# A change to a kernel

A Trainium2 kernel in raw Bass. Each change is traced through the code before it is run; then its result is given, and at the end why.

## The inputs

The reference program's inputs, by name, type and shape:

~~~text
L0_attn_x: float32 [16, 512, 128]
L0_attn_W_kv: float32 [128, 32]
L0_attn_g_kv: float32 [32]
L0_attn_W_kdec: float32 [32, 128]
L0_attn_W_vdec: float32 [32, 128]
L0_attn_W_q: float32 [128, 64]
L0_attn_W_qdec: float32 [64, 128]
L0_attn_W_krope: float32 [128, 512]
L0_attn_W_qrope: float32 [64, 512]
L0_attn_W_o: float32 [128, 128]
L0_ffn_router_w: float32 [16, 128]
L0_ffn_correction_bias: float32 [16]
L0_ffn_gate_w: float32 [16, 128, 32]
L0_ffn_up_w: float32 [16, 128, 32]
L0_ffn_down_w: float32 [16, 32, 128]
L0_ffn_shared_gate_w: float32 [256, 128]
L0_ffn_shared_up_w: float32 [256, 128]
L0_ffn_shared_down_w: float32 [128, 256]
~~~

## The kernel

This version passes the check below. Parts that the changes do not touch are left out, as marked.

~~~python
import concourse.bass as bass
from concourse import mybir
from contextlib import ExitStack
B, T, C = 16, 512, 128
NH, HD, RD = 16, 8, 32
FD = HD + RD
QR, KR = 64, 32
E, NG, HE = 16, 4, 32
EG = E // NG
TOPG, TOPK = 2, 4
HS = 256
P = 128
NT = T // P
RMS_EPS, LN_EPS = 1e-6, 1e-5
BH = P // FD
FR = BH * FD
SLOTS = (2 * NH + BH - 1) // BH * BH
FB = SLOTS // BH
HG = 4
GROUPS = NH // HG
PAIRS = NH // 2
SCALE = 1.0 / float(FD) ** 0.5
HIDDEN = -1e30
SLOT = 32
VW = HD + 1
PS = 5
MAX_STEPS = (((0, 3, 0),), ((0, 2, 0), (0, 0, 384)), ((1, 3, 0),), ((1, 2, 0), (1, 0, 384)),
             ((0, 1, 0), (1, 1, 256)))
EXP_STEPS = (((0, 0, 0),), ((0, 1, 0), (0, 3, 384)), ((1, 0, 0),), ((1, 1, 0), (1, 3, 384)),
             ((0, 2, 0), (1, 2, 256)))
SB = PS * PAIRS
SHARES = ((0, 3), (3, 6), (6, 8))
PARTS = 3
FT = 3
AHEAD = 13
def steady_steps():
    at = [[] for _ in range(SB)]
    def put(step, *item):
        at[step].append(item)
    put(10, "load_x", 2, 0, 0)
    put(0, "load_residual", -1, 0, 0)
    for n in range(2 * PARTS):
        put(n // 2, "stack", 0, 2, n)
        put(18 + n // 2, "stack", 1, 0, n)
        put(30 + n, "stack", 1, 1, n)
    put(19, "turn_x", 2, 0, 0)
    put(20, "latents", 2, 0, 0)
    put(4, "values", 0, 0, 0)
    for t, (d, k, q, c, f) in enumerate(((2, 22, 24, 4, (5, 6, 8)), (2, 26, 28, 5, (9, 10, 11)),
                                         (2, 33, 38, 7, (12, 13, 14)), (1, 10, 11, 12, (15, 16, 17)))):
        put(k, "k_rope", d, t, 0)
        put(q, "q_rope", d, t, 0)
        put(c, "contents", 1, t, 0)
        for n in range(3):
            put(f[n], "features", 1, t, n)
    for g in range(GROUPS):
        put((10 * g + 13) % SB, "pv", 0 if 10 * g + 13 < SB else -1, g, 0)
        put((10 * g + 15) % SB, "turn", 0 if 10 * g + 15 < SB else -1, g, 0)
        put((10 * g - 3) % SB, "rows", 0 if g else 1, g, 0)
    put(6, "turn_heads", -1, 0, 0)
    put(8, "project_out", -1, 0, 0)
    put(10, "x1", -1, 0, 0)
    put(28, "turn_x1", -1, 0, 0)
    put(30, "logits", -1, 0, 0)
    for n in range(7):
        put(n, "route", -2, n, 0)
    steps = []
    for n in range(SB):
        m = n + AHEAD
        steps.append(("max", m // SB, m % SB // PS, m % PS))
        steps += at[n]
        steps.append(("exp", 0, n // PS, n % PS))
    return steps
STEADY = steady_steps()
PHASES = {"before2": (2,), "before": (1, 2), "first": (0, 1, 2), "second": (-1, 0, 1, 2), "steady": (-2, -1, 0, 1, 2),
          "last2": (-2, -1, 0, 1), "last": (-2, -1, 0), "after": (-2, -1), "after2": (-2,)}
ITEMS = {phase: [item for item in STEADY if item[1] in batches] for phase, batches in PHASES.items()}
SCRATCH = ("turn_x", "latents", "k_rope", "q_rope", "contents", "features", "turn_heads",
           "project_out", "turn_x1", "logits")
SCRATCH_BANKS = (2, 3)
def scratch_uses(b, phase):
    def uses(p):
        return [item for item in ITEMS[p] if item[0] in SCRATCH]
    start = 0
    for p in PHASES:
        if p == phase:
            if p == "steady":
                start = len(uses(p)) // 2 * (b - 2) + start
            break
        start += len(uses(p)) // 2 * (B - 4 if p == "steady" else 1)
    return {"start": start} | {item: (n % 2, start + (n // 2 + 1)) for n, item in enumerate(uses(phase))}
MAX_BANKS = (0, 1, 6)
MAX_FREE = {m % 3: m + 1 - SB for m in range(SB - 3, SB)}
SCRATCH_END = sum(sum(item[0] in SCRATCH for item in ITEMS[p]) // 2 * (B - 4 if p == "steady" else 1) for p in PHASES)
def slots_of(n, i, share):
    u0, u1 = SHARES[share]
    heads = [h for h in range(2 * u0, 2 * u1) if (n * NH + h) % BH == i]
    return heads[0], heads[-1] + 1, (n * NH + heads[0]) // BH, (n * NH + heads[-1]) // BH + 1
STACKED = 16 * PARTS * BH
FE = E * HE
FH = FE + HS
HB = FH // P
ROUTED = FE // P
def chunk_items():
    items = []
    for n, block in enumerate([*range(ROUTED, HB), *range(ROUTED)]):
        items.append(("hidden", n, block))
        if n >= HB - NT:
            items.append(("down", n - (HB - NT), 0))
        if n == 3:
            items.append(("split", 0, 0))
    items += [("weights", 0, 0), ("norm", 0, 0)]
    return items
CHUNK_ITEMS = chunk_items()
def count_of(c):
    return c // 2 + 1
def after(engine, semaphore, value):
    if not isinstance(value, int) or value > 0:
        engine.wait_ge(semaphore, value)
def mla_moe_kernel(nc, x, w_qkv, w_kvdec, g_kv, w_qdec, w_krope, w_qrope, w_o, router, bias,
                   gate, up, down, sgate, sup, sdown, cos, sin, out, x1_dram, x1t_dram, cw_dram):
    f32, f32r, bf16 = mybir.dt.float32, mybir.dt.float32r, mybir.dt.bfloat16
    ALU, ACT, AX = mybir.AluOpType, mybir.ActivationFunctionType, mybir.AxisListType
    ctx = ExitStack()
    def sb(name, shape, dt=f32):
        return ctx.enter_context(nc.sbuf_tensor(name, shape, dt))
    def sem(name):
        return ctx.enter_context(nc.semaphore(name))
    with ctx:
# ... lines 130 to 141 left out
        ident = sb("ident", [P, P])
# ... lines 143 to 158 left out
        ks = sb("ks", [P, NH, T], f32r)
# ... lines 160 to 163 left out
        nm = sb("nm", [P, 2, NT, HG])
        rows = sb("rows", [HG, 1, 2, T], f32r)
        ot = sb("ot", [P, T])
        rs = sb("rs", [P, NT, HG])
        on = sb("on", [P, NT, NH, HD])
        st6 = sb("st6", [P, NT, 6])
        mv = sb("mv", [P, NT, 2])
        ve = sb("ve", [P, NT])
        rstd = sb("rstd", [P, NT])
        x1 = sb("x1", [P, NT, C])
# ... lines 174 to 185 left out
        wsum = sb("wsum", [P, 2, NT])
        wkvd = probs[:, 0, 0, :]
        psum = ctx.enter_context(nc.psum_tensor("psum", [P, 8, T], f32))
        s_w = sem("weights_loaded")
        s_zero = sem("pool_zeroed")
        s_const = sem("constants_made")
        CONSTS = 9
        s_x = sem("x_loaded")
        s_xr = sem("residual_loaded")
        s_made = [sem(f"scratch{k}_made") for k in range(2)]
        s_read = [sem(f"scratch{k}_read") for k in range(2)]
        s_qct = sem("latents_copied")
        s_ms = sem("mean_square_ready")
# ... lines 199 to 202 left out
        s_hi = sem("high_parts_ready")
        s_stk = [[sem(f"{x}_stacked{n}") for n in range(len(SHARES))] for x in "kq"]
        s_mx = sem("max_scores_made")
        s_mxr = sem("maxima_taken")
# ... lines 207 to 228 left out
        s_keptw = sem("expert_weights_stored")
# ... lines 230 to 232 left out
        def view(size):
            taken[0] += size
            return arena[:, taken[0] - size:taken[0]]
# ... lines 236 to 244 left out
        zd = [v[:, :, :].rearrange("p h d -> p (h d)").rearrange("p (n d) -> p n d", n=NT) for v in turned]
        yd = [v[:, :, :] for v in (xn, x1)]
# ... lines 247 to 271 left out
        s_rd = sem("chunk_rstd_ready")
        s_od = sem("chunk_normalised")
        s_out = [sem(f"chunk_stored{q}") for q in range(2)]
# ... lines 275 to 277 left out
        def _(sp):
# ... lines 279 to 285 left out
            def attend(b, phase):
                use = scratch_uses(b, phase)
                for item in ITEMS[phase]:
                    kind, d, u, k = item
                    c = b + d
                    if kind == "load_x":
                        after(sp, s_qct, c)
                        sp.dma_start(xn[:, :, :], x[c].rearrange("(n p) d -> p n d", p=P)).then_inc(s_x, 16)
                    elif kind == "load_residual":
                        after(sp, s_x1, NT * c)
                        sp.dma_start(xr[:, :, :], x[c].rearrange("(n p) d -> p n d", p=P)).then_inc(s_xr, 16)
                    elif kind == "stack":
                        if k == 0:
                            if u == 0:
                                n, made = use[("features", 1, NT - 1, 2)]
                                after(sp, s_read[n], made)
                            after(sp, s_exp, SB * (c - 1) + PS * SHARES[u][1])
                        n, part = k // PARTS, k % PARTS
                        stack, source = ((ks, (hi, lo, hi)), (qs, (hi, hi, lo)))[n]
                        for i in range(BH):
                            h0, h1, f0, f1 = slots_of(n, i, u)
                            sp.dma_start(stack[part * FD:part * FD + FD, h0:h1:BH, :].bitcast(f32),
                                         source[part][i * FD:i * FD + FD, f0:f1, :].bitcast(f32)).then_inc(s_stk[n][u], 16)
                    elif kind == "rows":
                        for n, ready in enumerate((s_mh, s_ml)):
                            after(sp, ready, GROUPS * c + u + 1)
                            sp.dma_start(qs[3 * FD + n:3 * FD + n + 1, HG * u:HG * u + HG, :].bitcast(f32),
                                         rows[:, 0, n, :].bitcast(f32)).then_inc(s_row[u], 16)
                    elif kind == "turn_x1":
                        after(sp, s_x1, NT * c + NT)
                        sp.dma_start(x1_dram[c].rearrange("(n p) d -> p n d", p=P), x1[:, :, :]).then_inc(s_kept, 16)
                    elif kind == "logits":
                        n, made = use[("turn_x1", -1, 0, 0)]
                        after(sp, s_read[n], made)
                        sp.dma_start(x1t_dram[c], x1t[:, :]).then_inc(s_keptt, 16)
                    elif kind == "route" and u == 6:
                        after(sp, s_cw, c + 1)
                        sp.dma_start(cw_dram[c], cw[:, :, :].rearrange("p n e -> p (n e)")).then_inc(s_keptw, 16)
            attend(-2, "before2")
            attend(-1, "before")
            attend(0, "first")
            attend(1, "second")
            attend(2, "steady")
            with sp.Fori(3, B - 2) as b:
                attend(b, "steady")
# ... lines 331 to 336 left out
            sp.wait_ge(s_keptt, 16 * (B - 1))
            sp.wait_ge(s_keptw, 16 * (B - 2))
            def chunk(c, q):
                if not isinstance(c, int) or c + 1 < B:
                    after(sp, s_u, HB * c)
                    after(sp, s_ct, c)
                    sp.dma_start(xdt[1 - q], x1t_dram[c + 1]).then_inc(s_dxt[1 - q], 16)
                    sp.dma_start(cwd[1 - q].rearrange("p n e -> p (n e)"), cw_dram[c + 1]).then_inc(s_dxt[1 - q], 16)
                    after(sp, s_zd, c)
                    sp.dma_start(xd[1 - q], x1_dram[c + 1].rearrange("(n p) d -> p n d", p=P)).then_inc(s_dx[1 - q], 16)
                if not isinstance(c, int) or c >= 1:
                    after(sp, s_od, NT * c)
                    sp.dma_start(out[c - 1].rearrange("(n p) d -> p n d", p=P), yd[1 - q]).then_inc(s_out[1 - q], 16)
            chunk(-1, 1)
            attend(B, "after")
            attend(B + 1, "after2")
            sp.wait_ge(s_kept, 16 * B)
            sp.wait_ge(s_keptt, 16 * B)
            sp.wait_ge(s_keptw, 16 * B)
            sp.wait_ge(s_pv, GROUPS * B)
            for dst, src, n in ((wdn[:, 0:FE], down, ROUTED), (wdn[:, FE:], sdown, HB - ROUTED)):
                sp.dma_start(dst.rearrange("p (k c) -> p k c", c=C), src.rearrange("(k p) c -> p k c", p=P)).then_inc(s_wd, 16)
            chunk(0, 0)
            chunk(1, 1)
            chunk(2, 0)
            chunk(3, 1)
            with sp.Fori(2, B // 2 - 1) as i:
                chunk(2 * i, 0)
                chunk(2 * i + 1, 1)
            chunk(B - 2, 0)
            chunk(B - 1, 1)
            chunk(B, 0)
            for q in range(2):
                sp.wait_ge(s_out[q], 16 * (B // 2))
        @block.gpsimd
        def _(pool):
            pool.memset(ident[:, :], 0.0).then_inc(s_zero, 1)
            pool.memset(identb[:, :], 0.0).then_inc(s_zero, 1)
            pool.memset(maskb[:, :], 0.0).then_inc(s_zero, 1)
            pool.memset(lower[:, :, :], 0.0).then_inc(s_zero, 1)
            pool.memset(feat[:, :, 2 * NH:, :], 0.0).then_inc(s_zero, 1)
            pool.memset(ones[:, :], 1.0).then_inc(s_const, 1)
            pool.memset(mhalf[:, :], -0.5).then_inc(s_const, 1)
            pool.wait_ge(s_zero, 5)
            for m in (ident, identb):
                pool.affine_select(out=m[:, :], in_=m[:, :], compare_op=ALU.not_equal, fill=1.0, base=0,
                                   pattern=[[-1, P]], channel_multiplier=1).then_inc(s_const, 1)
            pool.affine_select(out=maskb[:, :], in_=maskb[:, :], compare_op=ALU.is_ge, fill=HIDDEN, base=0,
                               pattern=[[-1, P]], channel_multiplier=1).then_inc(s_const, 1)
            pool.affine_select(out=lower[:, :, :], in_=lower[:, :, :], compare_op=ALU.is_ge, fill=1.0, base=0,
                               pattern=[[-1, E], [1, E]], channel_multiplier=0).then_inc(s_const, 1)
            def attend(b, phase):
                use = scratch_uses(b, phase)
                for item in ITEMS[phase]:
                    kind, d, u, k = item
                    c = b + d
                    if kind == "contents":
                        if u == 0:
                            after(pool, s_va, c)
                        after(pool, s_ms, NT * c + u + 1)
                        pool.tensor_tensor(out=rr[:, u:u + 1], in0=ms[:, u:u + 1], in1=mhalf[:, 0:1],
                                           op=ALU.pow).then_inc(s_rr, 1)
                    elif kind in ("k_rope", "q_rope"):
                        n = kind == "q_rope"
                        bank, made = use[item]
                        after(pool, s_read[bank], made)
                        rope = feat[:, u % FT, NH * n:NH * n + NH, HD:]
                        pool.tensor_tensor(out=rope, in0=rope, in1=turned[n][:, :, :], op=ALU.add).then_inc(s_rope, 1)
                    elif kind == "values":
                        after(pool, s_pv, GROUPS * c)
                        after(pool, s_vn, NT * c + NT)
                        pool.tensor_tensor(out=va[:, :, 0:NH * VW].rearrange("p n (h d) -> p n h d", h=NH)[:, :, :, 0:HD],
                                           in0=vn[:, :, :, :], in1=rr[:, :].unsqueeze(2).unsqueeze(3).to_broadcast([P, NT, NH, HD]),
                                           op=ALU.mult).then_inc(s_va, 1)
                    elif kind == "exp" and k == PS - 1:
                        after(pool, s_msk, 3 * (PAIRS * c + u))
                        after(pool, s_exp, PS * (PAIRS * c + u) + PS)
                        pool.tensor_tensor(out=tick[:, 1:2], in0=mhalf[:, 0:1], in1=mhalf[:, 0:1], op=ALU.add)
                        at = probs[:, (u // 2) % 2, :, :]
                        s = PS * (u % 2)
                        for part in (at[:, s:s + 4, 0:P], at[:, s + 1:s + 4:2, 3 * P:4 * P],
                                     at[:, s + 4, :].rearrange("p (a c) -> p a c", a=2)[:, :, 0:P]):
                            pool.affine_select(out=part, in_=part, compare_op=ALU.is_ge, fill=0.0, base=0,
                                               pattern=[[0, part.shape[1]], [1, P]],
                                               channel_multiplier=-1).then_inc(s_msk, 1)
                    elif kind == "route" and 2 <= u < 6:
                        n = NT * c + u - 2
                        after(pool, s_compared, n + 1)
                        pool.tensor_tensor(out=equal[:, :, :], in0=equal[:, :, :], in1=lower[:, :, :],
                                           op=ALU.mult).then_inc(s_pool, 1)
                        after(pool, s_pool, n + 1)
                        pool.tensor_tensor(out=above[:, :, :], in0=above[:, :, :], in1=equal[:, :, :],
                                           op=ALU.add).then_inc(s_above, 1)
                    elif kind == "x1":
                        after(pool, s_var, c + 1)
                        pool.tensor_tensor(out=rstd[:, :], in0=ve[:, :], in1=mhalf[:, :], op=ALU.pow).then_inc(s_rstd, 1)
            attend(-2, "before2")
            attend(-1, "before")
            attend(0, "first")
            attend(1, "second")
            attend(2, "steady")
            with pool.Fori(3, B - 2) as b:
                attend(b, "steady")
            attend(B - 2, "last2")
            attend(B - 1, "last")
            attend(B, "after")
            attend(B + 1, "after2")
            pool.wait_ge(s_pv, GROUPS * B)
            pool.memset(picks, 1.0).then_inc(s_pick, 1)
            pool.wait_ge(s_pick, 1)
            pool.affine_select(out=picks, in_=picks, compare_op=ALU.is_ge, fill=0.0, base=0,
                               pattern=[[1, FE]], channel_multiplier=-HE).then_inc(s_pick, 1)
            pool.wait_ge(s_pick, 2)
            pool.affine_select(out=picks, in_=picks, compare_op=ALU.is_ge, fill=0.0, base=HE - 1,
                               pattern=[[-1, FE]], channel_multiplier=HE).then_inc(s_pick, 1)
            def chunk(c, q):
                if not isinstance(c, int) or c >= 1:
                    after(pool, s_vd, c)
                    pool.tensor_tensor(out=rstd[:, :], in0=ve[:, :], in1=mhalf[:, :], op=ALU.pow).then_inc(s_rd, 1)
            chunk(0, 0)
            chunk(1, 1)
            chunk(2, 0)
            chunk(3, 1)
            with pool.Fori(2, B // 2 - 1) as i:
                chunk(2 * i, 0)
                chunk(2 * i + 1, 1)
            chunk(B - 2, 0)
            chunk(B - 1, 1)
            chunk(B, 0)
        @block.scalar
        def _(act):
            act.wait_ge(s_const, CONSTS)
            def attend(b, phase):
                use = scratch_uses(b, phase)
                for item in ITEMS[phase]:
                    kind, d, u, k = item
                    c = b + d
                    if item in use:
                        n, made = use[item]
                        bank = psum[:, SCRATCH_BANKS[n], :]
                    if kind == "turn_x":
                        after(act, s_made[n], made)
                        act.activation(xt[:, :], bank, ACT.Copy).then_inc(s_read[n], 1)
                    elif kind == "latents":
                        after(act, s_made[n], made)
                        act.activation(qct[:, :], bank[0:QR + KR, :], ACT.Copy).then_inc(s_qct, 1)
                        act.activation(sq[:, :], bank[0:QR + KR, :], ACT.Square).then_inc(s_read[n], 1)
                    elif kind == "contents":
                        after(act, s_va, c)
                        after(act, s_rr, NT * c + u + 1)
                        parts = bank[:, 0:3 * P].rearrange("p (n h d) -> p n h d", n=3, h=NH)
                        act.activation(vn[:, u, :, :], parts[:, 2, :, :], ACT.Copy).then_inc(s_vn, 1)
                        act.activation(feat[:, u % FT, NH:2 * NH, 0:HD], parts[:, 0, :, :], ACT.Copy)
                        act.activation(feat[:, u % FT, 0:NH, 0:HD], parts[:, 1, :, :], ACT.Copy,
                                       scale=rr[:, u:u + 1]).then_inc(s_read[n], 1)
                    elif kind == "features":
                        if u == 0:
                            for which, share in (((0, 0), (0, 1), (0, 2)), ((1, 0), (1, 1)), ((1, 2),))[k]:
                                after(act, s_stk[which][share], STACKED * c)
                        after(act, s_made[n], made)
                        f0, f1 = 4 * k, min(4 * k + 4, FB)
                        act.activation(hi[0:FR, f0:f1, u * P:u * P + P],
                                       bank[0:FR, 0:(f1 - f0) * P].rearrange("p (f t) -> p f t", t=P),
                                       ACT.Copy).then_inc(s_hi, 1)
                    elif kind == "exp":
                        m = PS * u + k
                        if m % (2 * PS) == 0:
                            after(act, s_pv, GROUPS * c + u // 2 - 1)
                        after(act, s_st, SB * c + m + 1)
                        act.activation(probs[:, (u // 2) % 2, PS * (u % 2) + k, :], psum[:, 4 + m % 2, :], ACT.Exp,
                                       scale=SCALE).then_inc(s_exp, 1)
                    elif kind == "rows":
                        after(act, s_row[(u - 1) % GROUPS], 32 * c + 32 if u else 32 * c)
                        after(act, s_nmt, GROUPS * c + u + 1)
                        act.activation(rows[:, 0, 0, :], psum[0:HG, 7, :], ACT.Copy).then_inc(s_mh, 1)
                    elif kind == "pv":
                        after(act, s_otr, GROUPS * c + u)
                        after(act, s_pv, GROUPS * c + u + 1)
                        act.activation(ot[:, :], psum[:, 7, :], ACT.Copy).then_inc(s_oc, 1)
                    elif kind == "turn_heads":
                        after(act, s_keptt, 16 * c)
                        after(act, s_made[n], made)
                        act.activation(ont[:, :], bank, ACT.Copy).then_inc(s_read[n], 1)
                    elif kind == "turn_x1":
                        after(act, s_made[n], made)
                        act.activation(x1t[:, :], bank, ACT.Copy).then_inc(s_read[n], 1)
                    elif kind == "logits":
                        after(act, s_cw, c)
                        after(act, s_made[n], made)
                        act.activation(sc[:, :, :], bank[:, 0:NT * E].rearrange("p (n e) -> p n e", n=NT), ACT.Exp,
                                       scale=-1.0).then_inc(s_read[n], 1)
# ... lines 528 to 536 left out
            for stacked in s_stk[0] + s_stk[1]:
                act.wait_ge(stacked, STACKED * B)
            act.wait_ge(s_we, 16 * 4)
            act.activation(w_hi, w_in, ACT.Copy).then_inc(s_wh, 1)
            def chunk(c, q):
                for kind, n, block in CHUNK_ITEMS:
                    if kind == "split" and (not isinstance(c, int) or c + 1 < B):
                        after(act, s_dxt[1 - q], 32 * count_of(c + 1))
                        after(act, s_u, HB * c)
                        act.activation(x_hi[1 - q], xdt[1 - q], ACT.Copy).then_inc(s_xh, 1)
                    elif kind == "weights" and (not isinstance(c, int) or c + 1 < B):
                        after(act, s_ct, c + 2)
                        act.activation(cw_hi[1 - q], psum[0:E, 4, :], ACT.Copy).then_inc(s_ch, 1)
                    elif kind == "hidden" and (not isinstance(c, int) or 0 <= c < B):
                        after(act, s_hu, HB * c + n - 1)
                        after(act, s_g, HB * c + n + 1)
                        act.activation(act_out[n % 2], psum[:, n % 2, :], ACT.Silu).then_inc(s_act, 1)
            chunk(-1, 1)
            attend(B, "after")
            attend(B + 1, "after2")
            act.wait_ge(s_pick, 3)
            act.activation(picks_r, picks, ACT.Copy).then_inc(s_wh, 1)
# ... lines 559 to 562 left out
            with act.Fori(2, B // 2 - 1) as i:
                chunk(2 * i, 0)
                chunk(2 * i + 1, 1)
            chunk(B - 2, 0)
            chunk(B - 1, 1)
            chunk(B, 0)
        @block.vector
        def _(dve):
            dve.memset(ks[96:P, :, :].bitcast(f32), 1.0).then_inc(s_const, 1)
            dve.memset(va[:, :, :], 1.0).then_inc(s_const, 1)
            dve.wait_ge(s_w, 16 * 11)
            dve.tensor_scalar(wkvg[QR:QR + KR, :], wkvd[QR:QR + KR, 0:2 * P], gkv[QR:QR + KR, 0:1], None,
                              ALU.mult).then_inc(s_const, 1)
            LINKS = {-2: 19, -1: 2}
            def attend(b, phase):
                use = scratch_uses(b, phase)
                linked = {-2: 0, -1: 0}
                def link(ins, d):
                    linked[d] += 1
                    ins.then_inc(s_dve[d], 1)
                    after(dve, s_dve[d], LINKS[d] * (b + d) + linked[d])
                for item in ITEMS[phase]:
# ... lines 585 to 589 left out
                    if kind in ("k_rope", "q_rope"):
# ... lines 591 to 594 left out
                        H = RD // 2
# ... lines 596 to 638 left out
                    elif kind == "project_out":
# ... lines 640 to 650 left out
                        link(a, -1)
                        dve.tensor_scalar(ve[:, :].unsqueeze(2), mv[:, :, 1:2], LN_EPS, None, ALU.add).then_inc(s_var, 1)
                    elif kind == "x1":
                        after(dve, s_rstd, c + 1)
# ... lines 655 to 727 left out
            DLINKS = 2
            def chunk(c, q):
                def link(ins, n):
                    ins.then_inc(s_dvd, 1)
                    after(dve, s_dvd, DLINKS * (c - 1) + n)
                for kind, n, block in CHUNK_ITEMS:
                    if kind == "split" and (not isinstance(c, int) or c + 1 < B):
                        after(dve, s_xh, c + 2)
                        dve.tensor_tensor(x_lo[1 - q], xdt[1 - q], x_hi[1 - q].bitcast(f32), ALU.subtract).then_inc(s_xl, 1)
                    elif kind == "weights" and (not isinstance(c, int) or c + 1 < B):
                        after(dve, s_ch, c + 2)
                        dve.tensor_tensor(cw_lo[1 - q], psum[0:E, 4, :], cw_hi[1 - q].bitcast(f32),
                                          ALU.subtract).then_inc(s_cl, 1)
                    elif kind == "hidden" and (not isinstance(c, int) or 0 <= c < B):
                        after(dve, s_act, HB * c + n + 1)
                        after(dve, s_u, HB * c + n + 1)
                        h = hid[q][block]
                        dve.tensor_tensor(h, psum[:, 2 + n % 2, :], act_out[n % 2], ALU.mult).then_inc(s_hu, 1)
                        if block < ROUTED:
                            after(dve, s_hu, HB * c + n + 1)
                            after(dve, s_cb, ROUTED * c + block + 1)
                            dve.tensor_tensor(h, psum[:, 4 + block % 2, :], h, ALU.mult).then_inc(s_hid, 1)
                    elif kind == "norm" and (not isinstance(c, int) or c >= 1):
                        after(dve, s_dx[1 - q], 16 * count_of(c - 1))
                        after(dve, s_dn, NT * c)
                        dve.tensor_tensor(zd[1 - q], psum[:, 6 + 1 - q, :].rearrange("p (n d) -> p n d", n=NT), xd[1 - q],
                                          ALU.add).then_inc(s_zd, 1)
                        after(dve, s_zd, c)
                        for t in range(NT):
                            a = dve.bn_stats(st6[:, t, :], zd[1 - q][:, t, :])
                        link(a, 1)
                        dve.tensor_copy(tick[:, 0:1], mhalf[:, 0:1])
                        for t in range(NT):
                            a = dve.bn_aggr(mv[:, t, :], st6[:, t, :])
                        link(a, 2)
                        dve.tensor_scalar(ve[:, :].unsqueeze(2), mv[:, :, 1:2], LN_EPS, None, ALU.add).then_inc(s_vd, 1)
                        after(dve, s_out[1 - q], 16 * (count_of(c - 1) - 1))
                        after(dve, s_rd, c)
                        for t in range(NT):
                            dve.tensor_scalar(yd[1 - q][:, t, :], zd[1 - q][:, t, :], mv[:, t, 0:1], rstd[:, t:t + 1],
                                              ALU.subtract, ALU.mult).then_inc(s_od, 1)
            chunk(-1, 1)
            attend(B, "after")
            attend(B + 1, "after2")
            chunk(0, 0)
            chunk(1, 1)
            chunk(2, 0)
            chunk(3, 1)
            with dve.Fori(2, B // 2 - 1) as i:
                chunk(2 * i, 0)
                chunk(2 * i + 1, 1)
            chunk(B - 2, 0)
            chunk(B - 1, 1)
            chunk(B, 0)
        @block.tensor
        def _(pe):
            pe.wait_ge(s_w, 16 * 11)
            pe.wait_ge(s_const, CONSTS)
            def attend(b, phase):
                use = scratch_uses(b, phase)
                def wait_use(item):
                    after(pe, s_read[use[item][0]], use[item][1])
                for item in ITEMS[phase]:
# ... lines 791 to 793 left out
                    if item in use:
                        n, made = use[item]
                        bank = psum[:, SCRATCH_BANKS[n], :]
                        after(pe, s_read[n], made - 1)
                    if kind == "turn_x":
# ... lines 799 to 802 left out
                    elif kind == "latents":
                        wait_use(("turn_x", d, 0, 0))
                        pe.matmul(bank[0:QR + KR, :], wqkv[:, :], xt[:, :], start=True, stop=True).then_inc(s_made[n], 1)
                    elif kind == "k_rope":
                        pe.matmul(bank, xt[:, at], wkr[:, :], start=True, stop=True).then_inc(s_made[n], 1)
                    elif kind == "q_rope":
                        if u == 0:
                            wait_use(("latents", 2, 0, 0))
                        pe.matmul(bank, qct[0:QR, at], wqr[:, :], start=True, stop=True).then_inc(s_made[n], 1)
                    elif kind == "contents":
                        pe.matmul(bank[:, 0:P], qct[0:QR, at], wqd[:, :], start=True, stop=True)
                        pe.matmul(bank[:, P:3 * P], qct[QR:QR + KR, at], wkvg[QR:QR + KR, :], start=True, stop=True)
                        pe.matmul(bank[:, 3 * P:3 * P + 1], sq[QR:QR + KR, at], ones[QR:QR + KR, :],
                                  start=True, stop=True).then_inc(s_made[n], 1)
                    elif kind == "features":
                        if k == 0:
# ... lines 819 to 825 left out
                    elif kind == "max":
                        m = PS * u + k
                        if (u in (u0 for u0, _ in SHARES)) and k == 0:
                            share = [u0 for u0, _ in SHARES].index(u)
                            for stacked in s_stk:
                                after(pe, stacked[share], STACKED * c + STACKED)
                        after(pe, s_mxr, SB * c + (m - 2 if m >= 3 else MAX_FREE[m]))
                        for i, qt, c0 in MAX_STEPS[k]:
                            w = (qt + 1) * P
                            dst = psum[:, MAX_BANKS[m % 3], c0:c0 + w]
                            pe.matmul(dst, qs[0:3 * FD, 2 * u + i, qt * P:qt * P + P],
                                      ks[0:3 * FD, 2 * u + i, 0:w], start=True, stop=False)
                            a = pe.matmul(dst[:, w - P:w], identb[:, :], maskb[:, :], start=False, stop=True)
                        a.then_inc(s_mx, 1)
                    elif kind == "rows":
                        after(pe, s_mxr, SB * c + 2 * PS * (u + 1))
                        after(pe, s_ml, GROUPS * c + u)
                        after(pe, s_on, GROUPS * c + u - 1)
                        for qt in range(NT):
                            a = pe.matmul(psum[0:HG, 7, qt * P:qt * P + P], nm[:, u % 2, qt, :], ident[:, :],
                                          start=True, stop=True)
                        a.then_inc(s_nmt, 1)
                    elif kind == "exp":
                        m = PS * u + k
                        if m % (2 * PS) == 0:
                            after(pe, s_row[u // 2], 32 * c + 32)
                        after(pe, s_exp, SB * c + m - 1)
                        for i, kt, c0 in EXP_STEPS[k]:
                            h = 2 * u + i
                            w = T - kt * P
                            a = pe.matmul(psum[:, 4 + m % 2, c0:c0 + w], ks[0:3 * FD + 2, h, kt * P:kt * P + P],
                                          qs[0:3 * FD + 2, h, kt * P:T], start=True, stop=True)
                        a.then_inc(s_st, 1)
                    elif kind == "pv":
                        if u == 0:
                            after(pe, s_va, c + 1)
# ... lines 862 to 884 left out
                    elif kind == "project_out":
                        wait_use(("turn_heads", d, 0, 0))
                        for t in range(NT):
                            a = pe.matmul(bank[:, t * P:t * P + P], ont[:, t * P:t * P + P], wo[:, :], start=True, stop=True)
# ... lines 889 to 894 left out
                    elif kind == "logits":
                        wait_use(("turn_x1", d, 0, 0))
                        for t in range(NT):
                            a = pe.matmul(bank[:, t * E:t * E + E], x1t[:, t * P:t * P + P], rw[:, :], start=True, stop=True)
# ... lines 899 to 907 left out
            attend(B - 1, "last")
            pe.wait_ge(s_mxr, SB * B)
            pe.wait_ge(s_exp, SB * B)
            def split_product(dst, cols, q):
                which, at = cols // T, slice(cols % T, cols % T + P)
                pe.matmul(dst, w_hi[:, which, at], x_hi[q], start=True, stop=False)
                pe.matmul(dst, w_hi[:, which, at], x_lo[q], start=False, stop=False)
                return pe.matmul(dst, w_lo[:, which, at], x_hi[q], start=False, stop=True)
            def chunk(c, q):
                for kind, n, block in CHUNK_ITEMS:
                    if kind == "weights" and (not isinstance(c, int) or c + 1 < B):
                        after(pe, s_dxt[1 - q], 32 * count_of(c + 1))
                        after(pe, s_hid, ROUTED * c + ROUTED - 1)
                        for t in range(NT):
                            a = pe.transpose(psum[0:E, 4, t * P:t * P + P], cwd[1 - q][:, t, :], ident[:, :])
                        a.then_inc(s_ct, 1)
                    elif kind == "hidden" and (not isinstance(c, int) or 0 <= c < B):
                        if n == 0:
                            after(pe, s_xl, c + 1)
                        at = block * P if block < ROUTED else 2 * T + (block - ROUTED) * P
                        step = T if block < ROUTED else HS
                        after(pe, s_act, HB * c + n - 1)
                        split_product(psum[:, n % 2, :], at, q).then_inc(s_g, 1)
                        after(pe, s_hu, HB * c + n - 1)
                        split_product(psum[:, 2 + n % 2, :], at + step, q).then_inc(s_u, 1)
                        if block < ROUTED:
                            if block == 0:
                                after(pe, s_cl, c + 1)
                            after(pe, s_hid, ROUTED * c + block - 1)
                            cols = slice(block * P, block * P + P)
                            dst = psum[:, 4 + block % 2, :]
                            pe.matmul(dst, picks_r[:, cols], cw_hi[q], start=True, stop=False)
                            pe.matmul(dst, picks_r[:, cols], cw_lo[q], start=False, stop=True).then_inc(s_cb, 1)
                    elif kind == "down" and (not isinstance(c, int) or c >= 1):
                        if n == 0:
                            after(pe, s_wd, 32)
                            after(pe, s_hu, HB * c)
                            after(pe, s_hid, ROUTED * c)
                            after(pe, s_zd, c - 2)
                        for k in range(HB):
                            a = pe.matmul(psum[:, 6 + 1 - q, n * P:n * P + P], hid[1 - q][k][:, n * P:n * P + P],
                                          wdn[:, k * C:k * C + C], start=k == 0, stop=k == HB - 1)
                        a.then_inc(s_dn, 1)
            chunk(-1, 1)
            attend(B, "after")
            attend(B + 1, "after2")
            pe.wait_ge(s_on, GROUPS * B)
            for n in range(2):
# ... lines 956 to 962 left out
            with pe.Fori(2, B // 2 - 1) as i:
                chunk(2 * i, 0)
                chunk(2 * i + 1, 1)
            chunk(B - 2, 0)
            chunk(B - 1, 1)
            chunk(B, 0)
def kernel(**inputs):
    import numpy as _np
    import concourse.bacc as _bacc
    from concourse import mybir as _mybir
    from concourse.bass_utils import run_bass_kernel_spmd as _run
    f = {k.split("_", 2)[2]: _np.asarray(v) for k, v in inputs.items() if k.startswith("L0_ffn")}
    a = {k.split("_", 2)[2]: _np.asarray(v) for k, v in inputs.items() if k.startswith("L0_attn")}
    inv_freq = 1.0 / 10000.0 ** (_np.arange(0, RD, 2, dtype=_np.float32) / RD)
    freqs = _np.outer(_np.arange(T, dtype=_np.float32), inv_freq)
    emb = _np.concatenate([freqs, freqs], -1)
    sign = _np.where(_np.arange(RD) < RD // 2, -1.0, 1.0)
    arrays = {
        "x": a["x"],
        "w_qkv": _np.concatenate([a["W_q"], a["W_kv"]], 1),
        "w_kvdec": _np.concatenate([a["W_kdec"], a["W_vdec"]], 1),
        "g_kv": a["g_kv"].reshape(KR, 1),
        "w_qdec": a["W_qdec"],
        "w_krope": a["W_krope"],
        "w_qrope": a["W_qrope"],
        "w_o": a["W_o"],
        "router": f["router_w"].T,
        "bias": f["correction_bias"],
        "gate": f["gate_w"].transpose(1, 0, 2).reshape(C, E * HE),
        "up": f["up_w"].transpose(1, 0, 2).reshape(C, E * HE),
        "down": f["down_w"].reshape(E * HE, C),
        "sgate": f["shared_gate_w"].T,
        "sup": f["shared_up_w"].T,
        "sdown": f["shared_down_w"].T,
        "cos": _np.cos(emb).astype(_np.float32),
        "sin": (_np.sin(emb) * sign).astype(_np.float32),
    }
    nc = _bacc.Bacc("TRN2", target_bir_lowering=False, num_devices=1)
    f32 = _mybir.dt.float32
    sent, args = {}, []
    for name, v in arrays.items():
        sent["in_" + name] = _np.ascontiguousarray(v)
        args.append(nc.dram_tensor("in_" + name, v.shape, f32, kind="ExternalInput").ap())
    args.append(nc.dram_tensor("out_0", (B, T, C), f32, kind="ExternalOutput").ap())
    args.append(nc.dram_tensor("x1_kept", (B, T, C), f32, kind="Internal").ap())
    args.append(nc.dram_tensor("x1t_kept", (B, C, T), f32, kind="Internal").ap())
    args.append(nc.dram_tensor("weights_kept", (B, P, NT * E), f32, kind="Internal").ap())
    mla_moe_kernel(nc, *args)
    r = _run(nc, [sent], core_ids=[0])
    return r.results[0]["out_0"]
~~~

## The check

Each version is built for the chip and then run in the instruction-level simulator with its race detector on. The run must end, and the outputs must be finite and agree with the reference within bounds. A version can fail by a data race, a semaphore race, a deadlock, NaN or inf, wrong values, a read of memory that it has not written, or a refusal by the build. The simulator fills memory that was never written with NaN and refuses most reads of bytes that still belong to an earlier tile.

## Change 1, to the kernel above

~~~diff
--- before.py
+++ after.py
@@ -32,38 +32,41 @@
 SHARES = ((0, 3), (3, 6), (6, 8))
 PARTS = 3
 FT = 3
+STACK_STEPS = ((18, 18, 19, 19, 20, 20), (30, 31, 32, 33, 34, 35), (40, 40, 41, 41, 42, 42))
+X_STEPS = (10, 19, 20)
+VALUES_STEP = 4
+TILE_STEPS = ((22, 24, 4, (5, 6, 8)), (26, 28, 5, (9, 10, 11)), (33, 38, 7, (12, 13, 14)), (50, 51, 12, (15, 16, 17)))
+PV_LAG, TURN_LAG = 13, 15
+ROWS_LEAD = 3
+OUT_STEPS = (6, 8, 10, 28, 30)
+ROUTE_STEPS = (0, 1, 2, 3, 4, 5, 6)
 AHEAD = 13
 def steady_steps():
     at = [[] for _ in range(SB)]
     def put(step, *item):
         at[step].append(item)
-    put(10, "load_x", 2, 0, 0)
     put(0, "load_residual", -1, 0, 0)
-    for n in range(2 * PARTS):
-        put(n // 2, "stack", 0, 2, n)
-        put(18 + n // 2, "stack", 1, 0, n)
-        put(30 + n, "stack", 1, 1, n)
-    put(19, "turn_x", 2, 0, 0)
-    put(20, "latents", 2, 0, 0)
-    put(4, "values", 0, 0, 0)
-    for t, (d, k, q, c, f) in enumerate(((2, 22, 24, 4, (5, 6, 8)), (2, 26, 28, 5, (9, 10, 11)),
-                                         (2, 33, 38, 7, (12, 13, 14)), (1, 10, 11, 12, (15, 16, 17)))):
-        put(k, "k_rope", d, t, 0)
-        put(q, "q_rope", d, t, 0)
+    for share, steps in enumerate(STACK_STEPS):
+        for n, step in enumerate(steps):
+            put(step % SB, "stack", int(step < SB), share, n)
+    put(X_STEPS[0], "load_x", 2, 0, 0)
+    put(X_STEPS[1], "turn_x", 2, 0, 0)
+    put(X_STEPS[2], "latents", 2, 0, 0)
+    put(VALUES_STEP, "values", 0, 0, 0)
+    for t, (k, q, c, f) in enumerate(TILE_STEPS):
+        put(k % SB, "k_rope", 2 if k < SB else 1, t, 0)
+        put(q % SB, "q_rope", 2 if q < SB else 1, t, 0)
         put(c, "contents", 1, t, 0)
         for n in range(3):
             put(f[n], "features", 1, t, n)
     for g in range(GROUPS):
-        put((10 * g + 13) % SB, "pv", 0 if 10 * g + 13 < SB else -1, g, 0)
-        put((10 * g + 15) % SB, "turn", 0 if 10 * g + 15 < SB else -1, g, 0)
-        put((10 * g - 3) % SB, "rows", 0 if g else 1, g, 0)
-    put(6, "turn_heads", -1, 0, 0)
-    put(8, "project_out", -1, 0, 0)
-    put(10, "x1", -1, 0, 0)
-    put(28, "turn_x1", -1, 0, 0)
-    put(30, "logits", -1, 0, 0)
-    for n in range(7):
-        put(n, "route", -2, n, 0)
+        for name, lag in (("pv", PV_LAG), ("turn", TURN_LAG)):
+            put((2 * PS * g + lag) % SB, name, 0 if 2 * PS * g + lag < SB else -1, g, 0)
+        put((2 * PS * g - ROWS_LEAD) % SB, "rows", 0 if g else 1, g, 0)
+    for name, step in zip(("turn_heads", "project_out", "x1", "turn_x1", "logits"), OUT_STEPS):
+        put(step, name, -1, 0, 0)
+    for n, step in enumerate(ROUTE_STEPS):
+        put(step, "route", -2, n, 0)
     steps = []
     for n in range(SB):
         m = n + AHEAD
@@ -105,8 +108,10 @@
     items = []
     for n, block in enumerate([*range(ROUTED, HB), *range(ROUTED)]):
         items.append(("hidden", n, block))
-        if n >= HB - NT:
-            items.append(("down", n - (HB - NT), 0))
+        if 1 <= n <= NT:
+            items.append(("down", n - 1, 0))
+        if n == 2:
+            items.append(("out", 0, 0))
         if n == 3:
             items.append(("split", 0, 0))
     items += [("weights", 0, 0), ("norm", 0, 0)]
@@ -189,7 +194,8 @@
         s_w = sem("weights_loaded")
         s_zero = sem("pool_zeroed")
         s_const = sem("constants_made")
-        CONSTS = 9
+        CONSTS = 7
+        s_ones = sem("stack_ones_made")
         s_x = sem("x_loaded")
         s_xr = sem("residual_loaded")
         s_made = [sem(f"scratch{k}_made") for k in range(2)]
@@ -321,6 +327,7 @@
                     elif kind == "route" and u == 6:
                         after(sp, s_cw, c + 1)
                         sp.dma_start(cw_dram[c], cw[:, :, :].rearrange("p n e -> p (n e)")).then_inc(s_keptw, 16)
+            sp.wait_ge(s_ones, 1)
             attend(-2, "before2")
             attend(-1, "before")
             attend(0, "first")
@@ -344,19 +351,19 @@
                     sp.dma_start(cwd[1 - q].rearrange("p n e -> p (n e)"), cw_dram[c + 1]).then_inc(s_dxt[1 - q], 16)
                     after(sp, s_zd, c)
                     sp.dma_start(xd[1 - q], x1_dram[c + 1].rearrange("(n p) d -> p n d", p=P)).then_inc(s_dx[1 - q], 16)
-                if not isinstance(c, int) or c >= 1:
-                    after(sp, s_od, NT * c)
-                    sp.dma_start(out[c - 1].rearrange("(n p) d -> p n d", p=P), yd[1 - q]).then_inc(s_out[1 - q], 16)
+                if not isinstance(c, int) or c >= 2:
+                    after(sp, s_od, NT * (c - 1))
+                    sp.dma_start(out[c - 2].rearrange("(n p) d -> p n d", p=P), yd[q]).then_inc(s_out[q], 16)
             chunk(-1, 1)
             attend(B, "after")
-            attend(B + 1, "after2")
             sp.wait_ge(s_kept, 16 * B)
             sp.wait_ge(s_keptt, 16 * B)
-            sp.wait_ge(s_keptw, 16 * B)
             sp.wait_ge(s_pv, GROUPS * B)
             for dst, src, n in ((wdn[:, 0:FE], down, ROUTED), (wdn[:, FE:], sdown, HB - ROUTED)):
                 sp.dma_start(dst.rearrange("p (k c) -> p k c", c=C), src.rearrange("(k p) c -> p k c", p=P)).then_inc(s_wd, 16)
             chunk(0, 0)
+            attend(B + 1, "after2")
+            sp.wait_ge(s_keptw, 16 * B)
             chunk(1, 1)
             chunk(2, 0)
             chunk(3, 1)
@@ -366,6 +373,7 @@
             chunk(B - 2, 0)
             chunk(B - 1, 1)
             chunk(B, 0)
+            chunk(B + 1, 1)
             for q in range(2):
                 sp.wait_ge(s_out[q], 16 * (B // 2))
         @block.gpsimd
@@ -384,7 +392,10 @@
             pool.affine_select(out=maskb[:, :], in_=maskb[:, :], compare_op=ALU.is_ge, fill=HIDDEN, base=0,
                                pattern=[[-1, P]], channel_multiplier=1).then_inc(s_const, 1)
             pool.affine_select(out=lower[:, :, :], in_=lower[:, :, :], compare_op=ALU.is_ge, fill=1.0, base=0,
-                               pattern=[[-1, E], [1, E]], channel_multiplier=0).then_inc(s_const, 1)
+                               pattern=[[-1, E], [1, E]], channel_multiplier=0).then_inc(s_zero, 1)
+            pool.wait_ge(s_zero, 6)
+            pool.memset(ks[96:P, :, :].bitcast(f32), 1.0).then_inc(s_ones, 1)
+            pool.wait_ge(s_ones, 1)
             def attend(b, phase):
                 use = scratch_uses(b, phase)
                 for item in ITEMS[phase]:
@@ -440,7 +451,6 @@
             attend(B - 2, "last2")
             attend(B - 1, "last")
             attend(B, "after")
-            attend(B + 1, "after2")
             pool.wait_ge(s_pv, GROUPS * B)
             pool.memset(picks, 1.0).then_inc(s_pick, 1)
             pool.wait_ge(s_pick, 1)
@@ -450,10 +460,11 @@
             pool.affine_select(out=picks, in_=picks, compare_op=ALU.is_ge, fill=0.0, base=HE - 1,
                                pattern=[[-1, FE]], channel_multiplier=HE).then_inc(s_pick, 1)
             def chunk(c, q):
-                if not isinstance(c, int) or c >= 1:
+                if not isinstance(c, int) or 1 <= c <= B:
                     after(pool, s_vd, c)
                     pool.tensor_tensor(out=rstd[:, :], in0=ve[:, :], in1=mhalf[:, :], op=ALU.pow).then_inc(s_rd, 1)
             chunk(0, 0)
+            attend(B + 1, "after2")
             chunk(1, 1)
             chunk(2, 0)
             chunk(3, 1)
@@ -463,6 +474,7 @@
             chunk(B - 2, 0)
             chunk(B - 1, 1)
             chunk(B, 0)
+            chunk(B + 1, 1)
         @block.scalar
         def _(act):
             act.wait_ge(s_const, CONSTS)
@@ -491,8 +503,11 @@
                                        scale=rr[:, u:u + 1]).then_inc(s_read[n], 1)
                     elif kind == "features":
                         if u == 0:
-                            for which, share in (((0, 0), (0, 1), (0, 2)), ((1, 0), (1, 1)), ((1, 2),))[k]:
-                                after(act, s_stk[which][share], STACKED * c)
+                            for which in range(2):
+                                for share in range(len(SHARES)):
+                                    blocks = {f for i in range(BH) for f in range(*slots_of(which, i, share)[2:])}
+                                    if blocks & set(range(4 * k, 4 * k + 4)):
+                                        after(act, s_stk[which][share], STACKED * c)
                         after(act, s_made[n], made)
                         f0, f1 = 4 * k, min(4 * k + 4, FB)
                         act.activation(hi[0:FR, f0:f1, u * P:u * P + P],
@@ -566,9 +581,9 @@
             chunk(B - 2, 0)
             chunk(B - 1, 1)
             chunk(B, 0)
+            chunk(B + 1, 1)
         @block.vector
         def _(dve):
-            dve.memset(ks[96:P, :, :].bitcast(f32), 1.0).then_inc(s_const, 1)
             dve.memset(va[:, :, :], 1.0).then_inc(s_const, 1)
             dve.wait_ge(s_w, 16 * 11)
             dve.tensor_scalar(wkvg[QR:QR + KR, :], wkvd[QR:QR + KR, 0:2 * P], gkv[QR:QR + KR, 0:1], None,
@@ -747,7 +762,7 @@
                             after(dve, s_hu, HB * c + n + 1)
                             after(dve, s_cb, ROUTED * c + block + 1)
                             dve.tensor_tensor(h, psum[:, 4 + block % 2, :], h, ALU.mult).then_inc(s_hid, 1)
-                    elif kind == "norm" and (not isinstance(c, int) or c >= 1):
+                    elif kind == "norm" and (not isinstance(c, int) or 1 <= c <= B):
                         after(dve, s_dx[1 - q], 16 * count_of(c - 1))
                         after(dve, s_dn, NT * c)
                         dve.tensor_tensor(zd[1 - q], psum[:, 6 + 1 - q, :].rearrange("p (n d) -> p n d", n=NT), xd[1 - q],
@@ -761,15 +776,16 @@
                             a = dve.bn_aggr(mv[:, t, :], st6[:, t, :])
                         link(a, 2)
                         dve.tensor_scalar(ve[:, :].unsqueeze(2), mv[:, :, 1:2], LN_EPS, None, ALU.add).then_inc(s_vd, 1)
-                        after(dve, s_out[1 - q], 16 * (count_of(c - 1) - 1))
-                        after(dve, s_rd, c)
-                        for t in range(NT):
-                            dve.tensor_scalar(yd[1 - q][:, t, :], zd[1 - q][:, t, :], mv[:, t, 0:1], rstd[:, t:t + 1],
+                    elif kind == "out" and (not isinstance(c, int) or c >= 2):
+                        after(dve, s_out[q], 16 * (count_of(c - 2) - 1))
+                        after(dve, s_rd, c - 1)
+                        for t in range(NT):
+                            dve.tensor_scalar(yd[q][:, t, :], zd[q][:, t, :], mv[:, t, 0:1], rstd[:, t:t + 1],
                                               ALU.subtract, ALU.mult).then_inc(s_od, 1)
             chunk(-1, 1)
             attend(B, "after")
+            chunk(0, 0)
             attend(B + 1, "after2")
-            chunk(0, 0)
             chunk(1, 1)
             chunk(2, 0)
             chunk(3, 1)
@@ -779,6 +795,7 @@
             chunk(B - 2, 0)
             chunk(B - 1, 1)
             chunk(B, 0)
+            chunk(B + 1, 1)
         @block.tensor
         def _(pe):
             pe.wait_ge(s_w, 16 * 11)
@@ -842,8 +859,7 @@
                         after(pe, s_ml, GROUPS * c + u)
                         after(pe, s_on, GROUPS * c + u - 1)
                         for qt in range(NT):
-                            a = pe.matmul(psum[0:HG, 7, qt * P:qt * P + P], nm[:, u % 2, qt, :], ident[:, :],
-                                          start=True, stop=True)
+                            a = pe.transpose(psum[0:HG, 7, qt * P:qt * P + P], nm[:, u % 2, qt, :], ident[:, :])
                         a.then_inc(s_nmt, 1)
                     elif kind == "exp":
                         m = PS * u + k
@@ -938,7 +954,7 @@
                             dst = psum[:, 4 + block % 2, :]
                             pe.matmul(dst, picks_r[:, cols], cw_hi[q], start=True, stop=False)
                             pe.matmul(dst, picks_r[:, cols], cw_lo[q], start=False, stop=True).then_inc(s_cb, 1)
-                    elif kind == "down" and (not isinstance(c, int) or c >= 1):
+                    elif kind == "down" and (not isinstance(c, int) or 1 <= c <= B):
                         if n == 0:
                             after(pe, s_wd, 32)
                             after(pe, s_hu, HB * c)
@@ -966,6 +982,7 @@
             chunk(B - 2, 0)
             chunk(B - 1, 1)
             chunk(B, 0)
+            chunk(B + 1, 1)
 def kernel(**inputs):
     import numpy as _np
     import concourse.bacc as _bacc
~~~

### Trace

1. Hunks in order.
 - Schedule tables: `STACK_STEPS`, `X_STEPS`, `TILE_STEPS` and others replace literals in `steady_steps`.
 - `chunk_items`: "down" moves to follow hidden 1..4; a new "out" follows hidden 2.
 - `CONSTS` goes from 9 to 7, and a new `s_ones` appears.
 - SP: waits `s_ones`; stores `out[c - 2]` from `yd[q]`; `attend(B + 1, "after2")` and the 16*B `s_keptw` wait move behind `chunk(0, 0)`; `chunk(B + 1, 1)` is added.
 - Pool: takes over the `ks[96:P]` memset; `lower` now increments `s_zero`; after2 moves; chunk gets an upper bound.
 - ACT: features waits are computed from `slots_of`.
 - DVE: loses the ks memset; norm is split into "norm" and "out"; after2 moves.
 - PE: "rows" uses `transpose` into bank 7; "down" is bounded at B.

2. Schedule equality. An item is (kind, d, u, k), so the old `put(n // 2, "stack", 0, 2, n)` is d=0, share 2, steps 0,0,1,1,2,2. New share 2 uses 40..42, which mod 40 gives 0..2 with `int(step < SB)`=0. Shares 0 and 1 give 18..20 and 30..35 with d=1. Tile 3 has k=50, q=51, giving steps 10, 11 and d=1. The `pv`, `turn` and `rows` formulas use 2*PS=10. Order within shared steps: step 10 is load_x, features, k_rope, x1 both ways; step 20 is stack then latents; step 0 is load_residual, stack, route. The item list is the same, so `scratch_uses` is unchanged.

3. Constants. The old nine were ones, mhalf, ident, identb, maskb, lower, ks, va and wkvg. Removing lower and ks leaves 7, as written. `s_zero` has five memset increments before the wait of 5; the sixth comes from `lower` after that wait, so neither wait can be met by another increment. `lower`'s printed reader is Pool's route product, behind Pool's own wait of 6.

4. Can the ks memset race with the stack DMAs? It covers partitions 96..127, and part 2 of the stack writes 80..119. SP runs `sp.wait_ge(s_ones, 1)` before any `attend`, so each ks stack DMA follows it. PE reads ks rows 0..119 after `s_stk`; rows 120, 121 are read in "exp", later on PE than "max", which waited on those stacks. The chain memset, `s_ones`, SP, `s_stk`, PE closes it. Pool writes SBUF here, which is legal.

5. Features waits. BH=3, FB=11. Slots: k heads 0..15, q heads 16..31. Blocks per share: k0 0-1, k1 2-3, k2 4-5; q0 5-7, q1 7-9, q2 9-10. Feature part 0 writes blocks 0..3 and waits for k0, k1. Part 1 (4..7) waits for k2, q0, q1. Part 2 (8..10) waits for q1, q2. Part 0 lost the wait on k2, but k2's source starts at block 4, which part 1 covers. Every `hi` block overwritten has its reader awaited.

6. Rows transpose. The destination is `psum[0:HG, 7, ...]`, input `nm` [128, 4] f32, identity f32 [128, 128]. The "weights" item already transposes f32 [128, 16] the same way. The Trainium skill's TensorE page gives a transpose as `in.T @ identity`, which is the former matmul. The data stays f32, so the pairing rule for 1- and 2-byte transposes does not apply.

7. Split norm, semaphore counts. Chunk 1 norms batch 0: `s_vd`=1, Pool gives `s_rd`=1. Chunk 2 "out" waits `s_rd`>=1, reads `zd[0]`, and writes `yd[0]` with `s_od`=4; SP chunk 2 waits NT*1=4 and stores `out[0]`. Chunk 5 (q=1) out: `s_out[1]`>=16*(count_of(3)-1)=16, the store of batch 1 issued in SP chunk 3. Chunk 17: `s_rd`>=16, `s_out[1]`>=112, `s_od`=64, and `out[15]` is stored. Each parity has 8 stores, so the final 128 is reached.

8. Does the delayed "out" lose `mv`, `rstd` or `ve` to the next norm? In chunk c "out" precedes "norm" on DVE, and norm waits `s_zd`>=c, incremented behind the "out" reads, before it rewrites `mv`. Pool overwrites `rstd` only after `s_vd`>=c, incremented after those reads. `ve` is rewritten in chunk c's norm, after "out" waited `s_rd`>=c-1, which shows Pool had read the former `ve`. `zd[q]` and norm's `zd[1 - q]` are different buffers. All three hold.

9. Down moved earlier. In chunk c it waits `s_hu`>=6c and `s_hid`>=4c, all of the previous chunk's hidden tiles, none needing a later PE instruction. Bank 6+1-q was last read by norm of chunk c-2, closed by `after(pe, s_zd, c - 2)`. DVE's overwriting of `hid[1 - q]` in chunk c+1 waits `s_u` increments issued on PE behind the downs.

10. After2 move: deadlock? After2 holds only "route" items, done by DVE, Pool and SP (attend is partly left out on DVE and PE; ACT's printed branches have none). DVE's `chunk(0, 0)` needs PE's products with `picks_r`, made by ACT after `s_pick` 3. Pool now makes picks before its after2, so Pool does not wait on DVE's route first. SP's chunk 0 loads batch 1, giving `s_dxt[1]`=32 for the weights item, before SP waits on `s_cw`. No cycle forms.

11. After2 move: data. Chunk 0 reads `cw_dram[1]`; SP earlier waited `s_keptw`>=16*(B-2), with exactly batches 0..13 issued then. The wait for all 16 still precedes chunk 1, and batch 15 is loaded in chunk 14. What the removed early `s_keptw` wait also covered is batch 15's route before `hid`, `xdt[1]`, `xd[1]` and `wdn` are written. The views' storage (arena) is left out; the printed names give no overlap with `equal`, `above`, `lower` or `cw`.

12. End chunks. At c=17, hidden, down, norm, split and weights are all guarded off; only "out" and the last store run. SP chunk c waits `s_zd`>=c before storing; DVE chunk c reaches its norm without that store, since its "out" needs only SP chunk c-2. Loop values such as `NT * (c - 1)` and `out[c - 2]` have the same form as the old ones.

13. Weighing: every printed count closes. The riskiest new accesses are the delayed reads of `mv` and `rstd`, closed by `after(dve, s_rd, c - 1)` and, with "out" before "norm", the `s_zd` and `s_vd` waits, and chunk 0 running ahead of the last route, where only the unseen storage layout could hurt. The forecast is a pass.

Verdict before the run: it passes the check (chance of passing: 86 in 100).

### Result

The version passed the check.

## Why change 1 passed

A near version failed with a data race:

~~~text
RaceCondition: Serialization hazard (Pool instruction with Q7 core 6 writing SBUF partitions 96-111 then Pool instruction with Q7 core 0 writing SBUF partitions 96-111): the earlier instruction is Pool instruction #16 and engine Pool is only synchronized with Pool instructions through #9 when the current instruction issues; two Q7 cores both reading, or both writing, the same 16 SBUF partitions at the same time can corrupt data and hang the Pool engine (seen on trn2 hardware). Make the Pool engine wait for the earlier instruction's completion before it issues the current one.
Earlier instruction:
[cut]
~~~

From that version to this one:

~~~diff
--- before.py
+++ after.py
@@ -195,5 +195,5 @@
         s_zero = sem("pool_zeroed")
         s_const = sem("constants_made")
-        CONSTS = 8
+        CONSTS = 7
         s_ones = sem("stack_ones_made")
         s_x = sem("x_loaded")
@@ -393,6 +393,8 @@
                                pattern=[[-1, P]], channel_multiplier=1).then_inc(s_const, 1)
             pool.affine_select(out=lower[:, :, :], in_=lower[:, :, :], compare_op=ALU.is_ge, fill=1.0, base=0,
-                               pattern=[[-1, E], [1, E]], channel_multiplier=0).then_inc(s_const, 1)
+                               pattern=[[-1, E], [1, E]], channel_multiplier=0).then_inc(s_zero, 1)
+            pool.wait_ge(s_zero, 6)
             pool.memset(ks[96:P, :, :].bitcast(f32), 1.0).then_inc(s_ones, 1)
+            pool.wait_ge(s_ones, 1)
             def attend(b, phase):
                 use = scratch_uses(b, phase)
~~~

The easiest place to break was the memset that moved from the Vector engine to Pool: `pool.memset(ks[96:P, :, :].bitcast(f32), 1.0)`. A Pool instruction's Q7 cores are counted from its operand's start partition, so core 0 writes partitions 96-111 here. In the full-height `affine_select` on `lower` just before it, core 6 serves those partitions.

The near version had no wait between the two. Its message names exactly this change of core, 6 then 0, on 96-111, with Pool synchronized only through #9. The earlier instruction, #16, is likely the `lower` select, since the message is cut.

Here `lower` increments `s_zero`, and `pool.wait_ge(s_zero, 6)` holds the memset until that select has completed. `pool.wait_ge(s_ones, 1)` then holds the next Pool instruction until the memset has completed. `CONSTS` falls from 8 to 7 because `lower` no longer counts in `s_const`.

The deciding rule comes from the message: two cores must not write the same 16 partitions at once. The Trainium skill's GPSIMD page supports a part of it: consecutive Pool instructions are no barrier between Q7 cores; the wait on the producer's semaphore it asks for is for a read of partitions that a different core wrote. In the earlier passing kernel the memset was `dve.memset`, so this Pool pair did not exist. Whether the second wait is needed on its own was not run.

On a chip. No chip run of this version is shown, and a pass in the simulator leaves that open.

The trace in hindsight. The forecast was right, but no step tested the hazard that mattered. Step 3 saw the wait of 6 and used it only for `lower`'s reader. Step 4 closed the `ks` memset against stack DMAs and PE reads, and "Pool writes SBUF here, which is legal" left its Pool neighbours and the later `s_ones` wait unexamined.

Step 12 is false where it says "SP chunk `c` waits `s_zd`>=c before storing": that wait lies under `c + 1 < B`, so chunks 15, 16 and 17 skip it, harmlessly. Step 11 is wrong to count `hid` among what SP's early `s_keptw` wait covered: the Vector engine writes `hid`, and in the printed lines what put batch 15's route before it was that engine's own order, `attend(B + 1, "after2")` ahead of `chunk(0, 0)`. The other recounted numbers hold: 7 constants, blocks 0 to 10, 112, 64 and 128.

Steps 10 and 11 leaned on left-out route code and arena layout; the pass settles those doubts for the simulator only.

To carry over. When an instruction with a start partition above 0 moves onto Pool, compare which Q7 core serves each 16 partitions in it and in its Pool neighbours, and look for a completion wait on both sides.
